# A change to a kernel

A Trainium2 kernel in raw Bass for eight cores. Each change is traced through the code before it is run; then its result is given, and at the end why.

## The inputs

From the reference program:

~~~python
kernel_name = 'mk_decoder_postln_d1_seqx_r4_c0ace6'
~~~

The reference program's inputs, by name, type and shape, before any split over the cores:

~~~text
x: float32 [4, 512, 256]
ctx_512: float32 [4, 1024, 128]
L0_attn_Wq: float32 [256, 1024]
L0_attn_Wk: float32 [256, 1024]
L0_attn_Wv: float32 [256, 1024]
L0_attn_Wo: float32 [1024, 256]
L0_attn_bo: float32 [256]
L0_xattn_Wk: float32 [256, 256]
L0_xattn_bk: float32 [256]
L0_xattn_Wq: float32 [256, 256]
L0_xattn_bq: float32 [256]
L0_xattn_Wv: float32 [256, 256]
L0_xattn_bv: float32 [256]
L0_xattn_Wck: float32 [128, 256]
L0_xattn_bck: float32 [256]
L0_xattn_Wcq: float32 [256, 256]
L0_xattn_bcq: float32 [256]
L0_xattn_Wcv: float32 [128, 256]
L0_xattn_bcv: float32 [256]
L0_xattn_Wp: float32 [256, 256]
L0_xattn_bp: float32 [256]
L0_ffn_w1: float32 [1024, 256]
L0_ffn_conv_w: float32 [1024, 1, 3]
L0_ffn_conv_b: float32 [1024]
L0_ffn_w2: float32 [256, 1024]
~~~

## The kernel

This version passes the check below. Parts that the changes do not touch are left out, as marked.

~~~python
from contextlib import ExitStack
import concourse.bass as bass
import numpy as np
from concourse import mybir
ALU = mybir.AluOpType
ACT = mybir.ActivationFunctionType
AX = mybir.AxisListType
F32 = mybir.dt.float32
F32R = mybir.dt.float32r
BF16 = mybir.dt.bfloat16
F16 = mybir.dt.float16
CORES = 8
P = 128
B, S, D = 4, 512, 256
CTX, CD = 1024, 128
H = 16
TT = S // P
KT = D // P
BANK = 512
HID = 1024
HC = HID // P
EPS = 1e-5
NEG = -1.0e30
ROUND = 12582912.0
DH1 = 64
KL, QH, QL, KH = range(4)
GRP = 4
WIDE_UNITS = [[(0, 0)], [(1, 0), (3, 384)], [(2, 0)]]
WIDE_WIDTHS = [512, 512, 256]
WIDE_ROW_UNITS = [[(3, 0, 0), (2, 1, 0), (0, 1, 384)], [(1, 2, 0)]]
WIDE_U, WIDE_R, WIDE_LAG, WIDE_RING = len(WIDE_UNITS), len(WIDE_ROW_UNITS), 2, 4
WIDE_BY_VECTOR = (0,)
WIDE_MAX_ROW = 96
EARLY = 6
TILE_STEP = P + 4
NQ = TILE_STEP + P
RUN = P + 2
TILE_COLS = [(0, P), (TILE_STEP, NQ)]
LATE = P
MASKED = NQ - LATE
OWN_TILES = [(0, 3), (1, 2)]
DH2 = 16
SCALE1, SCALE2 = DH1 ** -0.5, DH2 ** -0.5
BOTH = 2
MIXED = 2 * BOTH * DH2
STACK = MIXED + BOTH * DH2
ROWS2 = STACK + 2
V2 = 2 * DH2
PAIR_LOADS = 6
PAIRS = H // BOTH
QUAD = 4
QUADS = H // QUAD
RING2 = 4
PRING = 10
LAG = 2
UNIT_STEPS = 2
GROUPS = H // GRP
TOTAL_AT = 7
SUMS_AT, SCALES_AT = 2, 5
AWAKE = {2: 30, 8: 3, 9: 3, 10: 3, 11: 3, 12: 3, 13: 14, 14: 6, 15: 8}
HIDDEN_PARTS = ((0, 4), (4, 6), (6, 8))
def owners(units, who):
    count, out = {}, []
    for n in range(units):
        w = who(n)
        count[w] = count.get(w, 0) + 1
        out.append((w, count[w]))
    return out
def wide_blocks(u):
    return [(j, qt, c + (qt - j) * P) for j, c in WIDE_UNITS[u] for qt in range(j, TT)]
class Step:
    def __init__(self, t, near, pair, u):
        self.t, self.near, self.pair, self.u = t, near, pair, u
        self.quad = pair // 2
        self.slot = pair % RING2
        self.set = 2 * self.quad + int(near)
        self.pieces = [(u, 0, NQ, MASKED), (u + 2, LATE, MASKED, 0)] if near else [(u, 0, NQ, 0)]
        self.width = sum(w for _, _, w, _ in self.pieces)
CROSS_UNITS, NEAR_UNITS = CTX // P, 2
SINGLE_QUADS = (0,)
def second_steps():
    steps = []
    for q in range(QUADS):
        pairs = (2 * q, 2 * q + 1)
        if q in SINGLE_QUADS:
            order = [(False, p, u) for p in pairs for u in range(CROSS_UNITS)]
        else:
            order = [(False, p, u) for u in range(CROSS_UNITS) for p in pairs]
        order += [(True, p, u) for u in range(NEAR_UNITS) for p in pairs]
        for near, p, u in order:
            steps.append(Step(len(steps), near, p, u))
    return steps
STEPS = second_steps()
# ... lines 94 to 98 left out
FIRST = [min(s.t for s in STEPS if s.near == near and s.pair in pairs) for near, pairs in GROUPS2]
GROUP_OF = {(near, p): g for g, (near, pairs) in enumerate(GROUPS2) for p in pairs}
LAST_OF, LAST_IN_SET, FIRST_IN_SET = {}, {}, {}
# ... lines 102 to 105 left out
TICKS = len(STEPS) + LAG
SLOT_ORDER = [(near, p) for near, pairs in GROUPS2 for p in pairs]
CLEARED = {one: n + 1 for n, one in enumerate(one for one in SLOT_ORDER if one[1] >= RING2)}
TURN_AHEAD = 5
TURN_LAG = 3
FINISH_EARLY = {False: 61, True: 64}
LATE_UNITS = [("own", 0), ("own", 1)]
FINISH = {}
def group_units(g):
    near, pairs = GROUPS2[g]
    if near:
        return ([("near_b", g, p, ab) for p in pairs for ab in range(BOTH)] + [("near_a", g, ab) for ab in range(BOTH)]
                + [("halo", g, 0)])
    return ([("cross", g, p, ab, tile, half) for p in pairs for tile in range(2) for half in range(2) for ab in range(BOTH)]
            + [("halo", g, half) for half in range(2)])
HALO_ITEM = 2 * QUAD
def turn_items(g):
    pairs = GROUPS2[g][1]
    first, many = BOTH * (pairs[0] % 2), BOTH * len(pairs)
    tiles = [[QUAD * tile + n for n in range(first, first + many)] for tile in range(2)]
    return ([tiles[0] + tiles[1]] if len(pairs) == 1 else tiles) + [[HALO_ITEM]]
def side_schedule():
    at = {}
    def put(t, unit):
        at.setdefault(t, []).append(unit)
# ... lines 131 to 163 left out
SIDE, SIDE_AT = side_schedule()
SIDE_INDEX = {unit: n for n, unit in enumerate(SIDE)}
FIRST_SIDES = SIDE_INDEX["turn", 0, 0]
V_AT = FIRST_SIDES
SIDE_BANK = [n % 4 if n < FIRST_SIDES else n % 3 for n in range(len(SIDE))]
SIDE_BEFORE = [max((m for m in range(n) if SIDE_BANK[m] == SIDE_BANK[n]), default=None) for n in range(len(SIDE))]
BY_ACT_SIDE = [unit for unit in SIDE if unit[0] in ("join", "turn")]
KEPT_AT = {unit: n + 1 for n, unit in enumerate(BY_ACT_SIDE)}
SIDE_TICKS = max(max(SIDE_AT), TICKS + 1) + 1
SIDE_OWN = owners(len(SIDE), lambda n: "act" if SIDE[n] in KEPT_AT else "dve")
def last_turn(g):
    return ("turn", g, len(turn_items(g)) - 1)
def last_halo(g):
    return ("halo", g, 0 if GROUPS2[g][0] else 1)
# ... lines 178 to 188 left out
def banks2():
    out, turn = [], 0
    for kind, *what in UNITS2:
        if kind == "cv":
            out.append(4 + what[0])
        elif kind == "v":
            out.append(what[0] - 2)
        else:
            out.append(turn % 4)
            turn += 1
    return out
BANK2 = banks2()
BEFORE2 = [max((m for m in range(n) if BANK2[m] == BANK2[n]), default=None) for n in range(len(UNITS2))]
WIDE_TURNS = {(6, 1): 0, (7, 1): 1, (10, 1): 2, (11, 1): 3, (14, 1): 4, (15, 1): 5}
STAGED = [unit for unit in UNITS2 if unit[0] in ("q", "k", "cq", "ck")]
COLS = {"q": 0, "k": 1, "cq": 2, "ck": 3}
def decoder_layer(nc, a, out):
    ctx = ExitStack()
    with ctx:
        def sb(name, shape, dt, scope=ctx):
            return scope.enter_context(nc.sbuf_tensor(name, shape, dt))
        def sem(name):
            return ctx.enter_context(nc.semaphore(name))
# ... lines 212 to 264 left out
        winv = sb("winv", [P, 2], F32)
        mx = sb("mx", [P, GRP, TT], F32)
        halo_q = sb("halo_q", [P, 2 * RING2, P], F32R)
        nmx = sb("nmx", [P, GRP, 2, TT], F32R)
        nm = sb("nm", [2 * TT, GRP, P], F32R)
        rec = sb("rec", [P, 2, TT], F32)
        mx_half = sb("mx_half", [P, 2, HALO_ITEM + 1], F32)
        mx_own = sb("mx_own", [P, HALO_ITEM + 1], F32)
        mx_parts = sb("mx_parts", [P, 2, STACK + 2 * (HALO_ITEM + 1)], F32R)
        arena = ExitStack()
        first_chunks = sb("first_chunks", [P, EARLY, 4, S], F32, arena)
        w2n = sb("w2n", [P, 2, HID], F32, arena)
        w1n = sb("w1n", [P, HC, D], F32, arena)
# ... lines 278 to 325 left out
        wv = sb("wv", [P, KT, H * DH1], F32, sroom)
        other_slots = sb("other_slots", [P, GRP - 1, 4, S], F32, sroom)
        own_mask_in = sb("own_mask_in", [P, TT, MASKED], F32, sroom)
        halo_mask_in = sb("halo_mask_in", [P, TT, P], F32, sroom)
        del other_slots
        sroom.close()
        sroom = ExitStack()
        qk64 = sb("qk64", [P, GRP, 4, S], F32R, sroom)
        qk1 = qk64[:, :, 0:2]
        qk2 = qk64[:, :, 2:4]
        p_wide = sb("p_wide", [P, WIDE_RING, BANK], F32, sroom)
        pl_wide = sb("pl_wide", [P, WIDE_RING, BANK], F16, sroom)
# ... lines 338 to 363 left out
        ps = ctx.enter_context(nc.psum_tensor("ps", [P, 4, BANK], F32))
        ps_s = ctx.enter_context(nc.psum_tensor("ps_s", [P, 2, BANK], F32))
        ps_o = ctx.enter_context(nc.psum_tensor("ps_o", [P, 2, BANK], F32))
# ... lines 367 to 372 left out
        y_out = sem("y_out")
        N1 = 10 + 2 * EARLY
        own1 = owners(N1, lambda n: "act" if n < 2 else "dve")
        p1, p1_act, p1_dve = sem("p1"), sem("p1_act"), sem("p1_dve")
        v_a, v_b, v_c = sem("v_high"), sem("v_mid"), sem("v_low")
        qk_hi, slots_ready, x_bo = sem("qk_high"), sem("slots_ready"), sem("x_plus_bo")
        loaded = [sem(f"wide_loaded{s}") for s in range(GRP)]
        second_loaded = [sem(f"wide_second_loaded{s}") for s in range(GRP)]
        max_rows = [sem(f"wide_max_rows{s}") for s in range(GRP)]
        row_ready, row_read = sem("wide_row_ready"), sem("wide_row_read")
        maxed, max_turned, max_kept = sem("wide_maxed"), sem("wide_max_turned"), sem("wide_max_kept")
# ... lines 384 to 410 left out
        def upper(t):
            return t.bitcast(BF16).rearrange("p (n two) -> p n two", two=2)[:, :, 1]
        def wide_head(g, i):
            return g * GRP + 2 * (i % 2) + i // 2
        def bank1(n):
            return (ps_s if n % 4 < 2 else ps_o)[:, n % 2, :]
        def bank2(n):
            return ps[:, n % 4, :]
        def unit_bank(n):
            b = BANK2[n]
            return ps[:, b, :] if b < 4 else first_side_bank(b - 4)
        def first_side_bank(b):
            return ps_s[:, b, :] if b < 2 else ps_o[:, 3 - b, :]
        def v_unit(v):
            half, t = divmod(v, TT)
            return t, half
        def v_dst(m):
            t = vc16 if m < 4 else v16
            at = 2 * (m if m < 4 else m - 4)
            return t[:, :, at:at + 2, 0:DH2].rearrange("p h t d -> p t h d")
        def qpad_of(near, p, ab):
            return (qpad_n if near else qpad_c)[:, BOTH * (p % RING2) + ab, :]
        def keys_of(near, p):
            return (keys_n if near else keys_c)[:, p % RING2, :]
        def stage_of(m):
            which, c, half = STAGED[m]
            first, width = (0, NQ) if which in ("q", "cq") else (half * S, S)
            return staged[which, c][:, :, first:first + width]
        def pair_in(p):
            return 16 * PAIR_LOADS * (p // RING2 + 1)
        def mask_of(j):
            return own_mask[:, 2 * j + 1 if j < 2 else 2 * (j - 2), :]
        def tiles_of(t):
            return t[:, 0:2 * TILE_STEP].rearrange("p (s n) -> p s n", s=2)[:, :, 0:P]
        def side_bank(n):
            return first_side_bank(SIDE_BANK[n])
        def staged_bank(m):
            return unit_bank(AT2[STAGED[m]])
        def score_bank(s):
            return ps[:, 2 * (s.t % 2):2 * (s.t % 2) + 2, :]
        @block.sync
        def _(eng):
# ... lines 453 to 456 left out
            eng.dma_start(w1n[:], a["L0_ffn_w1"].rearrange("(c p) k -> p c k", p=P)).then_inc(i_weights, 16)
            eng.wait_ge(p1, 2 + 1)
            eng.dma_start(w2n[:], a["L0_ffn_w2"].rearrange("(m p) k -> p m k", p=P)).then_inc(i_weights, 16)
            for units, t, name in ((3, wq, "L0_attn_Wq"), (5, wk, "L0_attn_Wk")):
                eng.wait_ge(p1, 2 + units)
                eng.dma_start(t[:], a[name].rearrange("(k p) n -> p k n", p=P)).then_inc(w_in, 16)
            setup = [(convw[:], a["L0_ffn_conv_w"].rearrange("(c p) o k -> p c (o k)", p=P)),
# ... lines 464 to 474 left out
            def load_qk(s, g):
                half, c = slice(64 * (s // 2), 64 * (s // 2) + 64), 2 * g + s % 2
                for to, frm in ((qk1[0:64, s], qk[half, c, QH::2, :]), (qk1[64:128, s], qk[half, c, QL:, :])):
                    eng.dma_start(to.bitcast(F32), frm.bitcast(F32)).then_inc(loaded[s], 16)
            def load_second(s, g):
                half, c = slice(64 * (s // 2), 64 * (s // 2) + 64), 2 * g + s % 2
                eng.dma_start(qk2[0:64, s].bitcast(F32), qk[half, c, KL:QL, :].bitcast(F32))\
                   .then_inc(second_loaded[s], 16)
            def max_row(s):
                to = qk2[WIDE_MAX_ROW:WIDE_MAX_ROW + 2, s, 1, :]
                eng.dma_start(to.bitcast(F32).rearrange("r (a n) -> r a n", a=TT), nm[:, s, :].bitcast(F32))\
                   .then_inc(max_rows[s], 16)
            eng.wait_ge(slots_ready, 1)
            for s in (0, 2, 1, 3):
                eng.wait_ge(p1_dve, 8 + 2 * (s % 2 + 1))
                load_qk(s, 0)
            for s in range(GRP):
                load_second(s, 0)
            for s in range(2):
                eng.wait_ge(max_kept, s + 1)
                max_row(s)
            for g in range(GROUPS):
                for i in range(GRP):
                    if g + 1 < GROUPS:
                        eng.wait_ge(scored, (g * GRP + i + 1) * WIDE_U)
                        eng.wait_ge(p1_dve, 8 + 2 * (2 * (g + 1) + i % 2 + 1))
                        load_qk(i, g + 1)
                    if g * GRP + i + 2 < H:
                        eng.wait_ge(max_kept, g * GRP + i + 3)
                        max_row((i + 2) % GRP)
                    if g + 1 < GROUPS:
                        load_second(i, g + 1)
# ... lines 507 to 516 left out
            def staged_until(which, c):
                eng.wait_ge(st_lo, max(m for m, unit in enumerate(STAGED) if unit[0:2] == (which, c)) + 1)
            def load_keys(near, p):
                c, first = divmod(BOTH * p * DH2, P)
                src, to = staged["k" if near else "ck", c][first:first + BOTH * DH2], keys_of(near, p)
                for rows, part in ((slice(0, MIXED), src), (slice(MIXED, STACK), src[:, 0, :])):
                    eng.dma_start(to[rows, :].bitcast(F32), part.bitcast(F32)).then_inc(head_loaded[near][p % RING2], 16)
            def load_q(near, p):
                for ab in range(BOTH):
                    c, first = divmod((BOTH * p + ab) * DH2, P)
                    src, to = staged["q" if near else "cq", c][first:first + DH2], qpad_of(near, p, ab)
                    for row, part in ((2 * ab * DH2, src[:, 0, :].unsqueeze(1).broadcast_to([DH2, 2, NQ])),
                                      (MIXED + ab * DH2, src[:, 1, :])):
                        many = 2 * DH2 if row < MIXED else DH2
                        eng.dma_start(to[row:row + many, :].bitcast(F32), part.bitcast(F32))\
                           .then_inc(head_loaded[near][p % RING2], 16)
# ... lines 533 to 561 left out
        def _(eng):
            def free(owner, n, act, dve):
                if n >= 4:
                    who, count = owner[n - 4]
                    eng.wait_ge(act if who == "act" else dve, count)
            def turn(bank, src, n=4):
                for j in range(n):
                    mm = eng.transpose(bank[:, j * P:(j + 1) * P], src(j), ident[:, :])
                return mm
            def row_unit(n, r):
                s = n % GRP
                if r == 0:
                    eng.wait_ge(loaded[s], (n // GRP + 1) * 32)
                if n * WIDE_R + r > 1:
                    eng.wait_ge(row_read, n * WIDE_R + r - 1)
                for qt, bank, c in WIDE_ROW_UNITS[r]:
                    w = P * (qt + 1)
                    eng.matmul(ps[:, bank, c:c + w], qk1[:, s, 0, qt * P:(qt + 1) * P], qk1[:, s, 1, 0:w],
                               start=(c == 0), stop=True, skip_group_check=True)
                for qt, bank, c in WIDE_ROW_UNITS[r]:
                    mm = eng.matmul(ps[:, bank, c + qt * P:c + P * (qt + 1)], identb[:, :], mask_q[:, :],
                                    start=False, stop=True, skip_group_check=True)
                mm.then_inc(row_ready, 1)
            def turn_max(n):
                eng.wait_ge(maxed, n + 1)
                if n:
                    eng.wait_ge(max_kept, n)
                if n < 4:
                    eng.wait_ge(i_kept, (4, 4, 6, 8)[n])
                elif n - 4 < 2 * (8 - EARLY):
                    eng.wait_ge(p1_dve, 8 + 2 * EARLY + n - 3)
                elif sum(1 for head, _ in WIDE_TURNS if head + 1 < n):
                    eng.wait_ge(y1t_kept, sum(1 for head, _ in WIDE_TURNS if head + 1 < n))
                eng.transpose(ps[0:2 * TT, 3, 0:P], nmx[:, n % GRP, :, :].bitcast(F32).rearrange("p r t -> p (r t)"),
                              ident[:, :]).then_inc(max_turned, 1)
            def score(n, u):
                s = n % GRP
                if u == 0:
                    eng.wait_ge(max_rows[s], (n // GRP + 1) * 16)
                    eng.wait_ge(second_loaded[s], (n // GRP + 1) * 16)
                if n * WIDE_U + u > 1:
                    eng.wait_ge(exped, n * WIDE_U + u - 1)
                bank = (n * WIDE_U + u) % 2
                sub = slice(0, WIDE_MAX_ROW + 2)
                for j, c in WIDE_UNITS[u]:
                    q0 = j * P
                    dst = ps_s[:, bank, c:c + S - q0]
                    eng.matmul(dst, qk1[:, s, 1, q0:q0 + P], qk1[:, s, 0, q0:S], start=(c == 0), stop=False,
                               skip_group_check=True)
                    eng.matmul(dst, qk2[sub, s, 0, q0:q0 + P], qk2[sub, s, 1, q0:S], start=False, stop=True,
                               skip_group_check=True)
                for j, c in WIDE_UNITS[u]:
# ... lines 614 to 616 left out
            def weigh(n, u):
                s = (n * WIDE_U + u) % WIDE_RING
                h = wide_head(n // GRP, n % GRP)
                if u in WIDE_BY_VECTOR:
                    eng.wait_ge(split_v, n * len(WIDE_BY_VECTOR) + WIDE_BY_VECTOR.index(u) + 1)
# ... lines 622 to 639 left out
            def warm_up(n):
                for _ in range(n):
                    eng.matmul(ps[:, 3, 0:P], ones[:, :], ident[:, :], start=True, stop=True)
            eng.wait_ge(i_consts, 1)
            warm_up(3)
            for n in range(10):
                free(own1, n, p1_act, p1_dve)
                bank = bank1(n)
                if n < 2:
                    eng.wait_ge(x_in, 16)
                    mm = turn(bank, lambda t: xs[:, t, n * P:(n + 1) * P])
                else:
                    if n == 2:
                        warm_up(5)
                        eng.wait_ge(p1_act, 2)
                    t, half = v_unit(n - 2)
                    if t == 0:
                        eng.wait_ge(wv_in[half], 16)
                    if 2 < n < 6:
                        eng.wait_ge(v_a, n - 2)
                    if n == TOTAL_AT:
                        eng.wait_ge(i_sums, 2)
                        eng.matmul(ps[:, 3, 0:2], ones[:, :], wsum[:, :], start=True, stop=True).then_inc(i_total, 1)
                    for kt in range(KT):
                        mm = eng.matmul(bank, xt[:, kt, t * P:(t + 1) * P], wv[:, kt, half * 512:half * 512 + 512],
                                        start=(kt == 0), stop=(kt == KT - 1))
                mm.then_inc(p1, 1)
            def turn_ffn(n):
                if n in (0, 4):
                    eng.wait_ge(i_wq, n // 4 + 1)
                if n:
                    eng.wait_ge(i_kept, n)
                if n >= 4:
                    eng.wait_ge(max_kept, (n - 4) // 2 + 2)
                bank = ps[:, 3, :].bitcast(BF16)[:, 0:BANK]
                for j in range(4):
                    if n < 4:
                        src = w1q[:, 4 * (n % 2) + j, P * (n // 2):P * (n // 2) + P]
                    else:
                        src = w2q[:, j % 2, P * (2 * (n - 4) + j // 2):P * (2 * (n - 4) + j // 2) + P]
                    mm = eng.transpose(bank[:, j * P:(j + 1) * P], src, identb[:, :])
                mm.then_inc(i_turned, 1)
            eng.wait_ge(w_in, 32)
            def project(n, bank):
                c, which = divmod(n - 10, 2)
                w = wk if which else wq
                for kt in range(KT):
                    mm = eng.matmul(bank, w[:, kt, c * P:(c + 1) * P], xt[:, kt, :],
                                    start=(kt == 0), stop=(kt == KT - 1))
                mm.then_inc(p1, 1)
            for n in range(10, N1):
                if n in (N1 - 3, N1 - 2):
                    for r in range(WIDE_R):
                        row_unit(n - N1 + 3, r)
                if n == N1 - 1:
                    turn_max(0)
                if 16 <= n < 20:
                    turn_ffn(n - 16)
                free(own1, n, p1_act, p1_dve)
                project(n, bank1(n))
            turn_max(1)
            row_unit(2, 0)
            eng.wait_ge(p1_dve, 8 + 2 * EARLY)
            def between(n, u):
                k = 2 * n + u - 1
                if u and k < 4:
                    turn_ffn(4 + k)
                elif u == 1 and 2 <= n < 2 + 2 * (8 - EARLY):
                    eng.wait_ge(max_kept, n + 2)
                    project(N1 + n - 2, ps[:, 3, :])
                elif (n, u) in WIDE_TURNS:
                    c = WIDE_TURNS[n, u]
                    eng.wait_ge(stored, 4 * (c // 2) + 4)
                    eng.wait_ge(max_kept, min(n + 2, H))
                    turn(ps[:, 3, :], lambda t: y1[:, t, c * P:(c + 1) * P]).then_inc(y_turned, 1)
            def score_unit(t):
                n, u = divmod(t, WIDE_U)
                score(n, u)
                if u == 0 and n + 2 < H:
                    row_unit(n + 2, 1)
                between(n, u)
                if u == 2 and n + 3 < H:
                    row_unit(n + 3, 0)
                if u == 2 and n + 2 < H:
                    turn_max(n + 2)
            for t in range(WIDE_LAG):
                score_unit(t)
            for t in range(H * WIDE_U):
                if t + WIDE_LAG < H * WIDE_U:
                    score_unit(t + WIDE_LAG)
                weigh(*divmod(t, WIDE_U))
            def unit2(n):
                kind, *what = UNITS2[n]
                if BEFORE2[n] is not None:
                    who, count = own2[BEFORE2[n]]
                    eng.wait_ge(p2_act if who == "act" else p2_dve, count)
                product2(kind, what, unit_bank(n)).then_inc(p2, 1)
            def product2(kind, what, bank):
                if kind == "ct":
                    if what[0] == 0:
                        eng.wait_ge(row_read, H * WIDE_R)
                        eng.wait_ge(max_kept, H)
                        eng.wait_ge(y1t_kept, len(WIDE_TURNS))
                        eng.wait_ge(c_in, 16)
                    mm = turn(bank, lambda t: cs[:, 4 * what[0] + t, :])
                elif kind == "y":
# ... lines 746 to 801 left out
            def emptied(unit):
                who, count = own2[AT2[unit]]
                eng.wait_ge(p2_act if who == "act" else p2_dve, count)
            for n in range(AT2["v", 4]):
                unit2(n)
            def keys(j, n=P):
                return slice(j * P, j * P + n)
# ... lines 809 to 837 left out
                def head_in(p):
                    eng.wait_ge(head_loaded[near][p % RING2], pair_in(p))
                    if (near, p) in CLEARED:
                        eng.wait_ge(rows_cleared, CLEARED[near, p])
                def masked(dst, mask, j0):
                    for x in range(dst.shape[1] // P):
                        mm = eng.matmul(dst[:, x * P:(x + 1) * P], mask(j0 + x), identr[:, :], start=False, stop=True,
                                        skip_group_check=True)
                    return mm
# ... lines 847 to 878 left out
            def sides(t, some=slice(None)):
                for unit in SIDE_AT.get(t, [])[some]:
                    side(SIDE_INDEX[unit])
# ... lines 882 to 915 left out
            def keep_awake(n, bank):
                for _ in range(n):
                    eng.matmul(bank, identb[:, :], w1t[:, 0, 0:BANK], start=True, stop=True)
# ... lines 919 to 942 left out
            def project(x, c):
                lhs = yt_halo[:, c, :] if x == 2 else yt[:, c, TILE_COLS[x][0]:TILE_COLS[x][1]]
                return eng.matmul(ps[:, (1, 3, 2)[x], 0:D], lhs, wx["wxp"][:, c, :], start=(c == 0), stop=(c == KT - 1))
# ... lines 946 to 990 left out
        def _(eng):
            def table_for(func, x=0):
                eng.activation(unused[:, x:x + 1], eps[:, :], func)
            def norm_sd(n, t0, t1):
                eng.wait_ge(ln_var, n)
                eng.activation(sd[:, t0:t1], mv[:, t0:t1, 1], ACT.Sqrt, bias=eps[:, 0:1]).then_inc(ln_sd, 1)
            for n in range(2):
                eng.wait_ge(p1, n + 1)
                eng.activation(xt[:, n, :], bank1(n), ACT.Copy).then_inc(p1_act, 1)
            def v_part(v, at, src, done):
                t, half = v_unit(v)
                eng.activation(v64[:, 8 * half:8 * half + 8, t, at:at + 64], src.rearrange("p (h d) -> p h d", d=64),
                               ACT.Copy).then_inc(done, 1)
            for v in range(9):
                if v < 8:
                    eng.wait_ge(p1, 3 + v)
                    v_part(v, 0, bank1(v + 2), v_a)
                if v:
                    eng.wait_ge(p1_dve, v)
                    v_part(v - 1, 65, r1[:, (v - 1) % 2, :], v_b)
            def keep_ffn(n):
                eng.wait_ge(i_turned, n + 1)
                src = ps[:, 3, :].bitcast(BF16)[:, 0:BANK]
                if n < 4:
                    dst = w1t[:, n // 2, 512 * (n % 2):512 * (n % 2) + 512]
                else:
                    dst = w2t[:, 2 * (n - 4):2 * (n - 4) + 2, :].rearrange("p c n -> p (c n)")
                eng.activation(dst, src, ACT.Copy).then_inc(i_kept, 1)
            def qk_high(n, bank):
                eng.wait_ge(p1, 11 + n)
                c, which = divmod(n, 2)
                eng.activation(qk[:, c, KH if which else QH, :], bank, ACT.Copy).then_inc(qk_hi, 1)
            for n in range(2 * EARLY):
                if 6 <= n < 10:
                    keep_ffn(n - 6)
                qk_high(n, bank1(n + 10))
            eng.wait_ge(i_masks, 2)
            for t in range(H * WIDE_U):
# ... lines 1029 to 1035 left out
                if u and 2 * n + u - 1 < 4:
                    keep_ffn(4 + 2 * n + u - 1)
                elif u == 1 and 2 <= n < 2 + 2 * (8 - EARLY):
                    qk_high(2 * EARLY + n - 2, ps[:, 3, :])
                elif (n, u) in WIDE_TURNS:
                    c = WIDE_TURNS[n, u]
                    eng.wait_ge(y_turned, c + 1)
                    eng.activation(y1t[:, c, :], ps[:, 3, :], ACT.Copy).then_inc(y1t_kept, 1)
            def stage_hi(m):
                which, c, half = STAGED[m]
                w = NQ if which in ("q", "cq") else S
                eng.wait_ge(p2, AT2[STAGED[m]] + 1)
                eng.activation(stage_of(m)[:, 0, :], staged_bank(m)[:, 0:w], ACT.Identity,
                               bias=cols[:, COLS[which], c:c + 1]).then_inc(st_hi, 1)
            def copy2(unit, dst, w):
                n = AT2[unit]
                eng.wait_ge(p2, n + 1)
                eng.activation(dst, unit_bank(n)[:, 0:w], ACT.Copy).then_inc(p2_act, 1)
# ... lines 1054 to 1070 left out
            def keep_sums(which):
                eng.wait_ge(own_summed, LAST_IN_SET[which] // UNIT_STEPS + 1)
                eng.activation(sums[:, which, :], ps_o[:, 0, 0:NQ], ACT.Copy).then_inc(sums_kept, 1)
            def keep_side(unit):
                eng.wait_ge(side_ready, SIDE_INDEX[unit] + 1)
                bank = side_bank(SIDE_INDEX[unit])
                if unit[0] == "turn":
                    keep_turn(bank, *unit[1:])
                else:
                    keep_join(bank, *unit[1:])
# ... lines 1081 to 1095 left out
            def keep_join(bank, near, c, half):
                now, others = slice(64 * half, 64 * half + 64), slice(64 - 64 * half, P - 64 * half)
                if c > 0 and half == 0:
                    eng.wait_ge(y_done, 2 * (c - 1) + int(near) + 1)
                eng.activation(rec_own[now, int(near), :], bank[others, 0:NQ], ACT.Copy).then_inc(rec_kept, 1)
                eng.activation(y_near[now, :] if near else yt[now, c, :], bank[now, 0:NQ], ACT.Copy).then_inc(side_kept, 1)
# ... lines 1102 to 1124 left out
            def natural(dst, src):
                eng.activation(tiles_of(dst), src[:, 0:2 * P].rearrange("p (s n) -> p s n", s=2), ACT.Copy)
                return eng.activation(dst[:, P:P + 4], src[:, 2 * P:3 * P:32], ACT.Copy)
# ... lines 1128 to 1135 left out
            def runs_of(t):
                return t.rearrange("p (s n) -> p s n", s=2)
            def silu(c):
                eng.wait_ge(conved, c + 1)
                eng.activation(ht[:, c, :], conv[:, c % 2, :], ACT.Silu).then_inc(silued, 1)
                eng.wait_ge(silued, c + 1)
                if c > 1:
                    eng.wait_ge(largest_in, c - 1)
                eng.activation(habs[:, c % 2, :], ht[:, c, :], ACT.Abs).then_inc(absed, 1)
# ... lines 1145 to 1156 left out
        def _(eng):
# ... lines 1158 to 1160 left out
            eng.drain()
            def row_max(n, r):
                eng.wait_ge(row_ready, n * WIDE_R + r + 1)
                s = n % GRP
                for qt, bank, c in WIDE_ROW_UNITS[r]:
                    op = eng.tensor_reduce(mx[:, s, qt:qt + 1], ps[:, bank, c:c + P * (qt + 1)], AX.X, ALU.max)
                op.then_inc(row_read, 1)
                if r == WIDE_R - 1:
                    eng.drain()
                    eng.tensor_scalar(nmx[:, s, 0, :], mx[:, s, :], -1.0, None, ALU.mult)
                    eng.drain()
                    eng.scalar_tensor_tensor(out=nmx[:, s, 1, :], in0=mx[:, s, :], scalar=-1.0,
                                             in1=nmx[:, s, 0, :].bitcast(F32), op0=ALU.mult, op1=ALU.subtract)\
                       .then_inc(maxed, 1)
            def keep_max(n):
                eng.wait_ge(max_turned, n + 1)
                eng.tensor_copy(nm[:, n % GRP, :], ps[0:2 * TT, 3, 0:P]).then_inc(max_kept, 1)
            def split(n, u):
                t = n * WIDE_U + u
                w, s = WIDE_WIDTHS[u], t % WIDE_RING
                eng.wait_ge(exped, t + 1)
                eng.tensor_tensor(pl_wide[:, s, 0:w], p_wide[:, s, 0:w], upper(p_wide[:, s, 0:w]), ALU.subtract)\
                   .then_inc(split_v, 1)
            def store(n):
                eng.wait_ge(summed, (n + 1) * WIDE_U)
                o = ps_o[:, n % 2, 0:TT * 65].rearrange("p (t c) -> p t c", c=65)
                eng.reciprocal(rec[:, n % 2, :], o[:, :, 64])
                eng.drain()
                h = wide_head(n // GRP, n % GRP)
                eng.tensor_tensor(y1[:, :, h * DH1:(h + 1) * DH1], o[:, :, 0:DH1],
                                  rec[:, n % 2, :].unsqueeze(2).broadcast_to([P, TT, DH1]), ALU.mult)\
                   .then_inc(stored, 1)
            def unit(t):
                n, u = divmod(t, WIDE_U)
                if u in WIDE_BY_VECTOR:
                    split(n, u)
                if u == 1 and 2 <= n < 2 + 2 * (8 - EARLY):
                    qk_low(2 * EARLY + n - 2, ps[:, 3, :])
                if u == 0 and n + 2 < H:
                    row_max(n + 2, 1)
                if u == 2 and n + 3 < H:
                    row_max(n + 3, 0)
                if u == 2 and n + 2 < H:
                    keep_max(n + 2)
# ... lines 1205 to 1221 left out
            def natural(dst, src):
                eng.tensor_copy(tiles_of(dst), src[:, 0:2 * P].rearrange("p (s n) -> p s n", s=2))
                return eng.tensor_copy(dst[:, P:P + 4], src[:, 2 * P:3 * P:32])
            def scales(src, tiles, n, out_scale):
                eng.tensor_scalar(mc[:, 0:tiles], src, 1e-5, 1.0 / 127.0, ALU.max, ALU.mult)
                eng.drain()
                eng.reciprocal(inv[:, 0:tiles], mc[:, 0:tiles])
                eng.tensor_scalar(out_scale[:, 0:tiles], mc[:, 0:tiles], wscale[:, n:n + 1], None, ALU.mult)
                eng.drain()
            def weight_scales():
                eng.wait_ge(i_total, 1)
                eng.tensor_scalar(wscale[:, :], ps[:, 3, 0:2], 1.0 / (HID * D), 1e-5, ALU.mult, ALU.max)
                eng.drain()
                eng.reciprocal(winv[:, :], wscale[:, :])
                eng.drain()
            def quantise(n, step):
                w, q = ((w1n, w1q), (w2n, w2q))[n]
                if step == 0:
                    eng.tensor_scalar(w[:], w[:], winv[:, n:n + 1], ROUND, ALU.mult, ALU.add)
                elif step == 1:
                    eng.tensor_scalar(w[:], w[:], ROUND + 1, ROUND - 1, ALU.min, ALU.max)
                else:
                    eng.tensor_scalar(q[:], w[:], ROUND, None, ALU.subtract).then_inc(i_wq, 1)
                eng.drain()
            for v in range(8):
                eng.wait_ge(v_a, v + 1)
                if v > 1:
                    eng.wait_ge(v_c, v - 1)
                t, half = v_unit(v)
                eng.tensor_tensor(r1[:, v % 2, :].rearrange("p (h d) -> p h d", d=64),
                                  bank1(v + 2).rearrange("p (h d) -> p h d", d=64),
                                  v64[:, 8 * half:8 * half + 8, t, 0:64], ALU.subtract).then_inc(p1_dve, 1)
                if v == SUMS_AT:
                    eng.wait_ge(i_weights, 32)
                if v in (SUMS_AT, SUMS_AT + 1):
                    n, w = v - SUMS_AT, (w1n, w2n)[v - SUMS_AT]
                    eng.tensor_reduce(wsum[:, n:n + 1], w[:].rearrange("p c n -> p (c n)"), AX.X, ALU.add,
                                      apply_absolute_value=True).then_inc(i_sums, 1)
                if v == SCALES_AT:
                    weight_scales()
                if v >= SCALES_AT:
                    quantise(0, v - SCALES_AT)
            def qk_low(n, bank):
                eng.wait_ge(qk_hi, n + 1)
                c, which = divmod(n, 2)
                eng.tensor_tensor(qk[:, c, KL if which else QL, :], bank,
                                  qk[:, c, KH if which else QH, :].bitcast(F32), ALU.subtract).then_inc(p1_dve, 1)
            for n in range(2 * EARLY):
                qk_low(n, bank1(n + 10))
                if n < 3:
                    quantise(1, n)
                if n in (2 * EARLY - 4, 2 * EARLY - 3):
                    for r in range(WIDE_R):
                        row_max(n - 2 * EARLY + 4, r)
                if n == 2 * EARLY - 2:
                    keep_max(0)
            keep_max(1)
            row_max(2, 0)
            ahead = 3
            for t in range(ahead):
                unit(t)
            for n in range(H):
                for t in range(n * WIDE_U + ahead, min((n + 1) * WIDE_U + ahead, H * WIDE_U)):
                    unit(t)
                store(n)
            def full(unit):
                n = AT2[unit]
                eng.wait_ge(p2, n + 1)
                return unit_bank(n)
            def stage_lo(m):
                which, c, half = STAGED[m]
                w = NQ if which in ("q", "cq") else S
                eng.wait_ge(st_hi, m + 1)
                eng.scalar_tensor_tensor(out=stage_of(m)[:, 1, :], in0=staged_bank(m)[:, 0:w],
                                         scalar=cols[:, COLS[which], c:c + 1],
                                         in1=stage_of(m)[:, 0, :].bitcast(F32), op0=ALU.add, op1=ALU.subtract)\
                   .then_inc(p2_dve, 1)
                eng.drain().then_inc(st_lo, 1)
            def v_keep(m):
                unit = ("cv" if m < 4 else "v", m)
                eng.tensor_copy(v_dst(m), full(unit).rearrange("p (t h d) -> p t h d", t=2, d=DH2)).then_inc(p2_dve, 1)
            bank = full(("y", 7))
            eng.tensor_copy(y1t[:, 7, :], bank).then_inc(p2_dve, 1)
            eng.tensor_tensor(cols[:, 4, :], cols[:, 4, :], cols[:, 5, :], ALU.add)
            eng.wait_ge(x_bo, 1)
            for n in range(2):
                bank = full(("out", n))
                eng.tensor_tensor(x1[:, 2 * n:2 * n + 2, :], bank.rearrange("p (t d) -> p t d", t=2),
                                  xs[:, 2 * n:2 * n + 2, :], ALU.add).then_inc(p2_dve, 1)
                eng.drain()
                op = norm(x1, 2 * n, 2 * n + 2, n + 1)
                if n == 0:
                    for m in range(2):
                        stage_lo(m)
            op.then_inc(x1_done, 1)
            for m in (2, 3):
                stage_lo(m)
            for m in range(2):
                v_keep(m)
            stage_lo(4)
            v_keep(2)
            stage_lo(5)
            v_keep(3)
            for m in (6, 7, 8):
                stage_lo(m)
            def finish_maxima(g):
                halves = mx_half[:, 0], mx_half[:, 0 if GROUPS2[g][0] else 1]
                high, low = (mx_parts[:, g % 2, STACK + x::2] for x in range(2))
                eng.drain()
                eng.tensor_tensor(mx_own[:], *halves, ALU.max)
                eng.tensor_tensor(high, *halves, ALU.max)
                eng.drain()
                eng.tensor_tensor(low, mx_own[:], high.bitcast(F32), ALU.subtract).then_inc(own_maxed, 1)
# ... lines 1335 to 1396 left out
            def sides(t):
                for one in SIDE_AT.get(t, []):
                    side(SIDE_INDEX[one])
                for what in FINISH.get(t, []):
                    finish(*what)
# ... lines 1402 to 1428 left out
            def scale(c):
                eng.wait_ge(p3, 6 + c)
                eng.tensor_tensor(hpad[:, c % 3, :, 1:1 + P], tiles_of(bank2(c + 5)), tiles_of(tokscale[:, :]), ALU.mult)
                eng.tensor_tensor(hpad[:, c % 3, :, 0:RUN:RUN - 1],
                                  bank2(c + 5)[:, P:P + 4].rearrange("p (s n) -> p s n", s=2),
                                  tokscale[:, P:P + 4].rearrange("p (s n) -> p s n", s=2), ALU.mult).then_inc(p3_dve, 1)
            def last_tap(c):
                part = conv[:, c % 2, :].rearrange("p (s n) -> p s n", s=2)
                eng.scalar_tensor_tensor(out=part, in0=hpad[:, c % 3, :, 2:2 + P], scalar=convw[:, c, 2:3],
                                         in1=part, op0=ALU.mult, op1=ALU.add).then_inc(conved, 1)
            def largest(c):
                eng.wait_ge(absed, c + 1)
                if c:
                    eng.tensor_tensor(hmax[:, :], hmax[:, :], habs[:, c % 2, :], ALU.max).then_inc(largest_in, 1)
                else:
                    eng.tensor_copy(hmax[:, :], habs[:, 0, :]).then_inc(largest_in, 1)
# ... lines 1445 to 1449 left out
                    largest(c - 2)
                if c < HC:
                    eng.wait_ge(first_tap, c + 1)
                    last_tap(c)
                eng.drain()
                if c + 2 < HC:
                    scale(c + 2)
            eng.wait_ge(p3, 14)
            eng.tensor_reduce(am[:, 0:2], bank2(13)[:, 0:2 * P].rearrange("p (t n) -> p t n", t=2), AX.X, ALU.max)\
               .then_inc(p3_dve, 1)
            eng.drain()
            scales(am[:, 0:2], 2, 1, d2)
            for t in range(2):
                op = eng.tensor_scalar(diag[:, t, :], ident[:, :], inv[:, t:t + 1], None, ALU.mult)
            op.then_inc(diag_done, 1)
            eng.wait_ge(p3_act, 3)
            for first, last in HIDDEN_PARTS:
                h = ht[:, first:last, :]
                eng.tensor_tensor(h, h, tokscale[:, 0:2 * P].unsqueeze(1).broadcast_to([P, last - first, 2 * P]), ALU.mult)
                eng.drain()
                eng.tensor_scalar(hq[:, first:last, :], h, ROUND, ROUND, ALU.add, ALU.subtract).then_inc(hq_done, 1)
            for t in range(2):
                if t == 0:
                    eng.wait_ge(first_out, 1)
                else:
                    eng.wait_ge(p3, 16)
                op = eng.scalar_tensor_tensor(out=x2[:, t, :], in0=ps[:, 2 + t, 0:D], scalar=d2[:, t:t + 1],
                                              in1=x2[:, t, :], op0=ALU.mult, op1=ALU.add)
                eng.drain()
                eng.bn_stats(stats[:, t, :], x2[:, t, :])
            op.then_inc(p3_dve, 1)
            eng.drain()
            norm(x2, 0, 2, 4, True, out_done)
            eng.drain()
        @block.gpsimd
        def _(eng):
            for t in (ident, identb):
                eng.memset(t[:, :], 0.0)
            for t in (ones, mask_q, mask_k):
                eng.memset(t[:, :], 1.0 if t is ones else 0.0)
            eng.drain()
            for t in (ident, identb):
                eng.affine_select(out=t[:, :], in_=t[:, :], compare_op=ALU.not_equal, fill=1.0, base=0,
                                  pattern=[[-1, P]], channel_multiplier=1)
            eng.affine_select(out=mask_q[:, :], in_=mask_q[:, :], compare_op=ALU.is_ge, fill=NEG, base=0,
                              pattern=[[-1, P]], channel_multiplier=1)
            eng.affine_select(out=mask_k[:, :], in_=mask_k[:, :], compare_op=ALU.is_ge, fill=NEG, base=0,
                              pattern=[[1, P]], channel_multiplier=-1)
            eng.drain()
            eng.tensor_copy(identr[:, :], ident[:, :])
            eng.drain().then_inc(i_consts, 1)
            for v in range(8):
                eng.wait_ge(v_b, v + 1)
                t, half = v_unit(v)
                eng.tensor_tensor(v64[:, 8 * half:8 * half + 8, t, 129:193],
                                  r1[:, v % 2, :].rearrange("p (h d) -> p h d", d=64),
                                  v64[:, 8 * half:8 * half + 8, t, 65:129], ALU.subtract).then_inc(v_c, 1)
                if v == 0:
                    eng.memset(v64[:, :, :, 64:65], 1.0)
            eng.wait_ge(p1, 2 + 8)
            eng.drain()
            eng.memset(qk2[64:96, :, 1, :].bitcast(F32), 0.0)
            eng.memset(qk2[64:128, :, 0, :].bitcast(F32), 1.0)
            eng.drain().then_inc(slots_ready, 1)
            eng.wait_ge(i_loads, 16 * SETUP_LOADS)
            for first, last in ((0, 2), (2, 0)):
                op = eng.tensor_copy(own_mask[:, first // 2::2, :], own_mask_in[:, last:last + 2, :])
            op.then_inc(i_masks, 1)
            eng.tensor_copy(halo_mask[:], halo_mask_in[:]).then_inc(i_masks, 1)
            for t in range(H * WIDE_U):
                u = t % WIDE_U
                if u in WIDE_BY_VECTOR:
                    continue
                w, s = WIDE_WIDTHS[u], t % WIDE_RING
                eng.wait_ge(exped, t + 1)
                eng.tensor_tensor(pl_wide[:, s, 0:w], p_wide[:, s, 0:w], upper(p_wide[:, s, 0:w]), ALU.subtract)\
                   .then_inc(split_p, 1)
            eng.tensor_tensor(xs[:], xs[:], rows[:, 0, :].unsqueeze(1).broadcast_to([P, TT, D]), ALU.add)\
               .then_inc(x_bo, 1)
            eng.wait_ge(summed, H * WIDE_U)
            for t in (qpad_c, qpad_n):
                eng.memset(t[:].bitcast(F32), 0.0)
            eng.memset(halo_q[:].bitcast(F32), 0.0)
            eng.drain().then_inc(slots_set, 1)
            for t in (keys_c, keys_n):
                eng.memset(t[STACK:P].bitcast(F32), -1.0)
            eng.drain().then_inc(slots_set, 1)
            for t in (vc16, v16):
                eng.memset(t[:, :, :, DH2:V2], 1.0)
            eng.drain().then_inc(v_ones, 1)
            for kt in range(KT):
                eng.wait_ge(p2_act, own2[AT2["xo", kt]][1])
                eng.tensor_copy(xh[:, kt, :].rearrange("p (x n) -> p x n", x=4),
                                xo[:, kt, P:P + 4].unsqueeze(2).broadcast_to([P, 4, 32])).then_inc(halo_spread, 1)
            def spread_halo(near, p):
                s = p % RING2
                if p >= RING2:
                    eng.wait_ge(own_scored, LAST_OF[near, p - RING2] + 1)
                    eng.drain()
                    eng.memset((qpad_n if near else qpad_c)[STACK:P, BOTH * s:BOTH * s + BOTH, :].bitcast(F32), 0.0)
                    eng.drain().then_inc(rows_cleared, 1)
                eng.wait_ge(head_loaded[near][s], pair_in(p))
                if p >= RING2:
                    eng.wait_ge(side_ready, SIDE_INDEX[last_halo(GROUP_OF[near, p - RING2])] + 1)
                to = halo_q[0:STACK, RING2 * int(near) + s, 64 * (p % 2):64 * (p % 2) + 64].rearrange("p (n x) -> p n x", x=32)
                frm = (qpad_n if near else qpad_c)[0:STACK, BOTH * s:BOTH * s + BOTH, P:P + 4]
                eng.tensor_copy(to[:, :, 0:4], frm).then_inc(halo_set, 1)
            for near, p in SLOT_ORDER:
                spread_halo(near, p)
            for c in range(HC):
                eng.wait_ge(p3_dve, 4 + c)
                part = tq[:, c % 2, :].rearrange("p (s n) -> p s n", s=2)
                eng.tensor_scalar(part, hpad[:, c % 3, :, 0:P], convw[:, c, 0:1], None, ALU.mult)
                eng.drain()
                eng.wait_ge(mid, c + 1)
                eng.tensor_tensor(conv[:, c % 2, :], conv[:, c % 2, :], tq[:, c % 2, :], ALU.add).then_inc(first_tap, 1)
SETUP_LOADS = 15
SHAPES = {
# ... lines 1568 to 1576 left out
def build_program():
    nc = bass.Bass("TRN2", target_bir_lowering=False)
    aps = {n: nc.dram_tensor(f"in_{n}", shape, F32, kind="ExternalInput").ap() for n, shape in SHAPES.items()}
    out = nc.dram_tensor("out_y", (2 * P, D), F32, kind="ExternalOutput").ap()
    decoder_layer(nc, aps, out)
    return nc
# ... lines 1583 to 1590 left out
    def masks(key, token):
        return NEG if 0 <= token < key else 0.0
# ... lines 1593 to 1616 left out
    for core in range(CORES):
# ... lines 1618 to 1622 left out
    for core in range(CORES):
# ... lines 1624 to 1628 left out
~~~

## The check

Each version is built for the chip and then run in the instruction-level simulator with its race detector on. The run must end, and the outputs must be finite and agree with the reference within bounds. A version can fail by a data race, a semaphore race, a deadlock, NaN or inf, wrong values, a read of memory that it has not written, or a refusal by the build. The simulator fills memory that was never written with NaN and refuses most reads of bytes that still belong to an earlier tile.

## Change 1, to the kernel above

~~~diff
--- before.py
+++ after.py
@@ -688,10 +688,10 @@
                                     start=(kt == 0), stop=(kt == KT - 1))
                 mm.then_inc(p1, 1)
             for n in range(10, N1):
-                if n in (N1 - 3, N1 - 2):
+                if n in (N1 - 5, N1 - 3):
                     for r in range(WIDE_R):
-                        row_unit(n - N1 + 3, r)
-                if n == N1 - 1:
+                        row_unit((n - N1 + 5) // 2, r)
+                if n == N1 - 2:
                     turn_max(0)
                 if 16 <= n < 20:
                     turn_ffn(n - 16)
@@ -1270,10 +1270,10 @@
                 qk_low(n, bank1(n + 10))
                 if n < 3:
                     quantise(1, n)
-                if n in (2 * EARLY - 4, 2 * EARLY - 3):
+                if n in (2 * EARLY - 6, 2 * EARLY - 4):
                     for r in range(WIDE_R):
-                        row_max(n - 2 * EARLY + 4, r)
-                if n == 2 * EARLY - 2:
+                        row_max((n - 2 * EARLY + 6) // 2, r)
+                if n == 2 * EARLY - 3:
                     keep_max(0)
             keep_max(1)
             row_max(2, 0)
@@ -1498,7 +1498,16 @@
             eng.drain()
             eng.tensor_copy(identr[:, :], ident[:, :])
             eng.drain().then_inc(i_consts, 1)
+            eng.memset(qk2[64:96, 1:GRP, 1, :].bitcast(F32), 0.0)
+            eng.memset(qk2[64:128, 1:GRP, 0, :].bitcast(F32), 1.0)
+            eng.drain()
             for v in range(8):
+                if v == 7:
+                    eng.wait_ge(p1, 2 + 8)
+                    eng.drain()
+                    eng.memset(qk2[64:96, 0, 1, :].bitcast(F32), 0.0)
+                    eng.memset(qk2[64:128, 0, 0, :].bitcast(F32), 1.0)
+                    eng.drain().then_inc(slots_ready, 1)
                 eng.wait_ge(v_b, v + 1)
                 t, half = v_unit(v)
                 eng.tensor_tensor(v64[:, 8 * half:8 * half + 8, t, 129:193],
@@ -1506,11 +1515,6 @@
                                   v64[:, 8 * half:8 * half + 8, t, 65:129], ALU.subtract).then_inc(v_c, 1)
                 if v == 0:
                     eng.memset(v64[:, :, :, 64:65], 1.0)
-            eng.wait_ge(p1, 2 + 8)
-            eng.drain()
-            eng.memset(qk2[64:96, :, 1, :].bitcast(F32), 0.0)
-            eng.memset(qk2[64:128, :, 0, :].bitcast(F32), 1.0)
-            eng.drain().then_inc(slots_ready, 1)
             eng.wait_ge(i_loads, 16 * SETUP_LOADS)
             for first, last in ((0, 2), (2, 0)):
                 op = eng.tensor_copy(own_mask[:, first // 2::2, :], own_mask_in[:, last:last + 2, :])
~~~

### Trace

1. Hunks in order.
   - PE projection loop: both row units of head 0 and head 1 move from `n` = 19, 20 to `n` = 17, 19. `turn_max(0)` moves from 21 to 20. Touched: `ps` banks 0 to 3, `loaded`, `row_ready`, `row_read`, `maxed`, `max_turned`, `i_kept`.
   - Vector `qk_low` loop: the `row_max` calls move from `n` = 8, 9 to 6, 8. `keep_max(0)` moves from 10 to 9.
   - Pool: constants for slots 1 to 3 of `qk2` are set right after `i_consts`. Slot 0 is set at `v == 7`, behind `wait_ge(p1, 2 + 8)`, and `slots_ready` is raised there.
   - Pool: the old block after the `v` loop goes, with its p1 wait and its drains.

2. Indices. `N1 = 10 + 2*6 = 22`, so `(N1 - 5, N1 - 3)` = (17, 19), and `(n - 17)//2` gives heads 0 and 1. On Vector `(6, 8)` and `(n - 6)//2` give heads 0 and 1. The orders match, so `row_ready` counts 1, 2, 3, 4 correspond to heads 0, 0, 1, 1.

3. Early memset: may slots 1 to 3 be written while V projections still read `wv`? `wv` is 2*1024*4 = 8192 bytes per partition, and `other_slots` is 3*4*512*4 = 24576. `qk64` is 4*4*512*4 = 32768, which is their sum. One slot is 8192 bytes. `qk64` is the first tensor of the reopened room, so slot 0 lies over `wv` and slots 1 to 3 over `other_slots`, which is deleted unused. What might precede `wv` in the first room is among the left-out lines; the sizes and the name agree with this reading. `own_mask_in` starts beyond 32768, outside `qk64`.

4. Slot 0: `wv` is read by units 2 to 9. `p1` is raised once per unit, by PE only, so `p1 >= 10` means all ten are complete; the Trainium skill's page on TensorE says matmuls complete in program order. The slot 0 memsets come after that wait. Closed by `eng.wait_ge(p1, 2 + 8)`.

5. Does the wait inside the Pool loop form a cycle? At `v == 7` Pool has raised `v_c` to 7.
   - PE unit 9 needs unit 5 freed, whose owner count is 4, so `p1_dve >= 4`. Vector at v = 3 needs `v_c >= 2`.
   - Unit 7 needs `i_sums` 2, raised by Vector at v = 3 from weights alone.
   - Vector's v = 7 needs `v_c >= 6`, which is already reached.
   - ACT's v loop needs `p1` and `p1_dve` only.
   None of these needs Pool's eighth subtraction, so there is no cycle.

6. Operands of the new memsets: partitions 64:96 and 64:128, as in the removed lines, with `1:GRP` or `0` in the slot dimension. The SBUF operand stays within three dimensions and partitions come from dim 0. Rows 96:98 of index 1, which `max_row` fills, are outside `64:96`. All four memsets precede the drain that raises `slots_ready`, and sync waits for that before its first `load_qk`.

7. Waits lost with the removed block. `slots_ready` used to follow the v = 7 subtraction, which reads `r1[:, 1]` and writes `v64` heads 8 to 15 at t = 3; it now precedes it. Does a reader of that low part lose its order? Head 8 needs `n // GRP >= 2`, so the first possible reader is `weigh(8, ...)`. Pool issues the `own_mask` and `halo_mask` copies after the subtraction, and each Q7 core takes its instructions in order, so a later completion across all eight cores covers the earlier op. ACT waits for `i_masks` 2 before its wide loop, and PE's weighing follows from `exped` and `split_v`. Pool's later `split_p` increments also cover it. The order holds without `slots_ready`. The omitted part of `weigh` is not needed for this.

8. The ones column `v64[..., 64:65]`, set at v = 0, is before the `v == 7` drain, so it is still behind `slots_ready`. The copies into `own_mask` still follow the p1 wait in Pool order.

9. PE n = 17, `row_unit(0, 0)`: it waits for `loaded[0] >= 32`. Sync's `load_qk(0, 0)` needs `slots_ready` and `p1_dve >= 10`, which is `qk_low(1)`, unit 11. That is four units behind what PE has issued by then. Slot 1 needs 12, `qk_low(3)`, which also precedes n = 19. The DMAs read c = 0 and c = 1 of `qk`, which those counts cover. No cycle.

10. Row banks. Head 0 uses `ps` 0, 1, then 2, with no earlier user in the printed lines. Head 1, r = 0 waits for `row_read >= 1`, and r = 1 for `row_read >= 2`. Vector gives these after `qk_low(6)`, which needs unit 16 only, and unit 16 is issued before n = 17. The last reduce in `row_max` carries the increment for its unit, after the other reads of those banks. Closed.

11. Vector at n = 8: `qk_low(8)` needs unit 18, then `row_max(1, ...)` needs `row_ready` 3 and 4, issued at PE n = 19 before anything that needs more from Vector than head 0. Unit 19 itself needs unit 15 freed, `p1_dve` 14, `qk_low(5)`. Closed.

12. Bank 3. `turn_ffn(3)` runs at n = 19. `turn_max(0)` at n = 20 waits for `i_kept >= 4`. Could ACT be stuck short of that? `keep_ffn(3)` stands before `qk_high(9)` and after `qk_high(8)`, which needs `p1 >= 19`, unit 18. `i_turned` 4 comes from PE n = 19. So ACT reaches it, and its read of bank 3 is complete before the transpose writes. No `turn_ffn` runs at n = 20 or 21.

13. Vector at n = 9: `qk_low(9)` needs unit 19, then `keep_max(0)` needs `max_turned` 1. PE issues that at n = 20, after `maxed >= 1` from Vector n = 6. Units 20 and 21 need `p1_dve` 15 and 16, `qk_low(6)` and `qk_low(7)`, both past. After the loop `turn_max(1)` waits for `maxed` 2 and `max_kept` 1, which Vector gives at n = 8 and 9. The next bank 3 writer is thus ordered behind `keep_max(0)`.

14. Tail: `row_unit(2, 0)` waits for `row_read >= 3`, given at Vector n = 8. The `max_kept` order 1, 2, ... is unchanged for sync's `max_row(0)`, `max_row(1)`. No semaphore gains a second incrementing engine. The row-maximum and projection arithmetic is unchanged.

15. Weighing: the riskiest new access is the early memset of slots 1 to 3, closed by the byte sum of `wv` and `other_slots` against `qk64`. Next is the earlier `turn_max(0)`, closed by `i_kept >= 4`. No fault was found; a small doubt stays with the left-out allocations. The forecast is that the version should pass.

Verdict before the run: it passes the check (chance of passing: 88 in 100).

### Result

The version passed the check. It also gave the right result on a Trainium2 chip.

## Why change 1 passed

A near version failed with a data race:

~~~text
RaceCondition: Serialization hazard (Pool instruction with Q7 core 0 writing SBUF partitions 64-79 then Pool instruction with Q7 core 4 writing SBUF partitions 64-79): the earlier instruction is Pool instruction #20 and engine Pool is only synchronized with Pool instructions through #14 when the current instruction issues; two Q7 cores both reading, or both writing, the same 16 SBUF partitions at the same time can corrupt data and hang the Pool engine (seen on trn2 hardware). Make the Pool engine wait for the earlier instruction's completion before it issues the current one.
Earlier instruction:
[cut]
~~~

From that version to this one:

~~~diff
--- before.py
+++ after.py
@@ -1499,10 +1499,11 @@
             eng.tensor_copy(identr[:, :], ident[:, :])
             eng.drain().then_inc(i_consts, 1)
-            for s in range(1, GRP):
-                eng.memset(qk2[64:96, s, 1, :].bitcast(F32), 0.0)
-                eng.memset(qk2[64:128, s, 0, :].bitcast(F32), 1.0)
+            eng.memset(qk2[64:96, 1:GRP, 1, :].bitcast(F32), 0.0)
+            eng.memset(qk2[64:128, 1:GRP, 0, :].bitcast(F32), 1.0)
+            eng.drain()
             for v in range(8):
                 if v == 7:
                     eng.wait_ge(p1, 2 + 8)
+                    eng.drain()
                     eng.memset(qk2[64:96, 0, 1, :].bitcast(F32), 0.0)
                     eng.memset(qk2[64:128, 0, 0, :].bitcast(F32), 1.0)
~~~

The place that could most easily have broken is Pool's own queue. The memsets on `qk2[64:96, ...]` and `qk2[64:128, ...]` start at partition 64, so core 0 writes partitions 64-79. The subtraction into `v64[:, ...]` starts at partition 0, so core 4 writes them. `wait_ge(v_b, ...)` and `wait_ge(p1, 2 + 8)` wait for other engines and do not show that Pool's previous instruction has finished.

The near version had neither the `eng.drain()` before `for v in range(8)` nor the one before the slot 0 memsets. Its message names core 0, then core 4, on partitions 64-79. That is likely the last early memset (#20) against the first subtraction. The first added drain closes that pair, and the second closes the reverse pair, subtraction 6 against the slot 0 memset. `eng.drain().then_inc(slots_ready, 1)` separates those memsets from subtraction 7.

The rule comes from the message: two cores both reading, or both writing, the same 16 partitions need a wait for completion; here the drains give it. The Trainium skill's GPSIMD page adds that consecutive Pool instructions are no barrier between cores. In the starting kernel a drain stood on each side of the four-slot memsets. Merging the per-slot memsets does not decide this, since they all start at 64.

The trace in hindsight. The forecast was right, but no step tested the Pool core overlap. Step 6 uses a drain only for `slots_ready`, and step 15 ranks the early memset as riskiest for its space, not for its neighbours on Pool. Step 5 is false in "raised by Vector at v = 3 from weights alone": that reduce also stands behind `v_a >= 4` and `v_c >= 2`; both are reachable, so there is still no cycle. Step 9 is false in "four units behind": unit 16 is the last projection issued before `row_unit(0, 0)`, and 16 - 11 = 5. Step 3 rested partly on left-out allocations; the pass settles that doubt for the simulator, and the right result on the chip supports it there.

To carry over. When Pool memsets that start at partition 64 are moved next to Pool instructions that start at partition 0, check that a drain or completion wait stands at each boundary, since different Q7 cores then serve the same 16 partitions.
